# First full version of a hand-synchronised post-LN transformer block: chunked linear attention pipelined with a block-quantised FFN over five engine streams

A Trainium2 kernel in raw Bass, reviewed for correctness before it was run.

## The reference

~~~python
import numpy as np
import jax
import jax.numpy as jnp
def _softmax(x, axis=-1):
    return jax.nn.softmax(x, axis=axis)
def _gelu(x):
    return jax.nn.gelu(x, approximate=True)
def _silu(x):
    return jax.nn.silu(x)
def _sigmoid(x):
    return jax.nn.sigmoid(x)
def _layernorm(x, axis=-1, eps=1e-05):
    m = jnp.mean(x, axis=axis, keepdims=True)
    v = jnp.var(x, axis=axis, keepdims=True)
    return (x - m) / jnp.sqrt(v + eps)
def _scatter_add(tgt, idx, src, axis=0):
    return tgt.at[idx].add(src)
def _segment_sum(src, seg, n):
    return jax.ops.segment_sum(src, seg, n)
kernel_name = 'mk_seq_postln_d1_jaxref_r4_80e6c5'
def setup_inputs(seed: int=0):
    np.random.seed(seed)
    _w = jnp.asarray
    def _L0_attn_setup():
        import jax, jax.numpy as jnp
        import numpy as np
        N_EMBD = 256
        N_HEAD = 16
        HEAD_SIZE = N_EMBD // N_HEAD
        B, T = (8, 1024)
        EPS = 0.001
        key = jax.random.key(seed)
        k1, k2, k3 = jax.random.split(key, 3)
        x = jax.random.normal(k1, (B, T, N_EMBD), dtype=jnp.float32)
        Wqkv = jax.random.normal(k2, (3 * N_EMBD, N_EMBD), dtype=jnp.float32) * 0.02
        bqkv = jnp.zeros((3 * N_EMBD,), dtype=jnp.float32)
        Wproj = jax.random.normal(k3, (N_EMBD, N_EMBD), dtype=jnp.float32) * 0.02
        bproj = jnp.zeros((N_EMBD,), dtype=jnp.float32)
        scale = jnp.asarray(1.0 / np.sqrt(HEAD_SIZE), dtype=jnp.float32)
        return {'x': x, 'Wqkv': Wqkv, 'bqkv': bqkv, 'Wproj': Wproj, 'bproj': bproj, 'scale': scale}
    _L0_attn_in = _L0_attn_setup()
    def _L0_ffn_setup():
        import jax, jax.numpy as jnp
        import numpy as np
        B, S, N_EMBD = (4, 1024, 256)
        HIDDEN = 4 * N_EMBD
        M_BITS_FC = 3
        M_BITS_PROJ = 3
        BLOCK_K = 32
        def block_quant(v, m_bits, bk):
            *lead, K = v.shape
            vb = v.reshape(*lead, K // bk, bk)
            amax = jnp.max(jnp.abs(vb), axis=-1, keepdims=True)
            tiny = jnp.asarray(2.0 ** (-126), v.dtype)
            e = jnp.floor(jnp.log2(jnp.maximum(amax, tiny)))
            scale = jnp.exp2(e - m_bits)
            q = jnp.round(vb / scale) * scale
            q = vb + jax.lax.stop_gradient(q - vb)
            return q.reshape(v.shape)
        def lowprec_linear(x, w, b, m_bits, bk):
            xq = block_quant(x, m_bits, bk)
            wq = block_quant(w, m_bits, bk)
            return jnp.einsum('bsk,nk->bsn', xq, wq) + b
        key = jax.random.key(seed)
        k0, k1, k2 = jax.random.split(key, 3)
        x = jax.random.normal(k0, (B, S, N_EMBD), jnp.float32)
        w_fc = jax.random.normal(k1, (HIDDEN, N_EMBD), jnp.float32) * (1.0 / np.sqrt(N_EMBD))
        b_fc = jnp.zeros((HIDDEN,), jnp.float32)
        w_proj = jax.random.normal(k2, (N_EMBD, HIDDEN), jnp.float32) * (1.0 / np.sqrt(HIDDEN))
        b_proj = jnp.zeros((N_EMBD,), jnp.float32)
        return {'x': x, 'w_fc': w_fc, 'b_fc': b_fc, 'w_proj': w_proj, 'b_proj': b_proj}
    _L0_ffn_in = _L0_ffn_setup()
    _d = {'L0_attn_x': _L0_attn_in['x'], 'L0_attn_Wqkv': _L0_attn_in['Wqkv'], 'L0_attn_bqkv': _L0_attn_in['bqkv'], 'L0_attn_Wproj': _L0_attn_in['Wproj'], 'L0_attn_bproj': _L0_attn_in['bproj'], 'L0_attn_scale': _L0_attn_in['scale'], 'L0_ffn_w_fc': _L0_ffn_in['w_fc'], 'L0_ffn_b_fc': _L0_ffn_in['b_fc'], 'L0_ffn_w_proj': _L0_ffn_in['w_proj'], 'L0_ffn_b_proj': _L0_ffn_in['b_proj']}
    _x0 = _d['L0_attn_x']
    _d['L0_attn_x'] = jax.random.normal(jax.random.fold_in(jax.random.key(seed), 1), (2, 2048, 256), dtype=_x0.dtype)
    del _x0
    return _d
def reference(L0_attn_x, L0_attn_Wqkv, L0_attn_bqkv, L0_attn_Wproj, L0_attn_bproj, L0_attn_scale, L0_ffn_w_fc, L0_ffn_b_fc, L0_ffn_w_proj, L0_ffn_b_proj):
    def _L0_attn_ref(x, Wqkv, bqkv, Wproj, bproj, scale):
        import jax, jax.numpy as jnp
        import numpy as np
        N_EMBD = 256
        N_HEAD = 16
        HEAD_SIZE = N_EMBD // N_HEAD
        B, T = (8, 1024)
        EPS = 0.001
        Bsz, Tlen, C = x.shape
        H, D = (N_HEAD, HEAD_SIZE)
        qkv = jnp.einsum('btc,ec->bte', x, Wqkv) + bqkv
        q, k, v = jnp.split(qkv, 3, axis=-1)
        q = q.reshape(Bsz, Tlen, H, D) * scale
        k = k.reshape(Bsz, Tlen, H, D) * scale
        v = v.reshape(Bsz, Tlen, H, D)
        q = jax.nn.elu(q) + 1.0
        k = jax.nn.elu(k) + 1.0
        kv = k * v
        k_cumsum = jnp.cumsum(k, axis=1)
        kv_cumsum = jnp.cumsum(kv, axis=1)
        denom = jnp.einsum('bthd,bthd->bth', q, k_cumsum)
        denom = jnp.clip(denom, EPS, None)[..., None]
        y = q * kv_cumsum / denom
        y = y.reshape(Bsz, Tlen, C)
        return jnp.einsum('btc,ec->bte', y, Wproj) + bproj
    def _L0_ffn_ref(x, w_fc, b_fc, w_proj, b_proj):
        import jax, jax.numpy as jnp
        import numpy as np
        B, S, N_EMBD = (4, 1024, 256)
        HIDDEN = 4 * N_EMBD
        M_BITS_FC = 3
        M_BITS_PROJ = 3
        BLOCK_K = 32
        def block_quant(v, m_bits, bk):
            *lead, K = v.shape
            vb = v.reshape(*lead, K // bk, bk)
            amax = jnp.max(jnp.abs(vb), axis=-1, keepdims=True)
            tiny = jnp.asarray(2.0 ** (-126), v.dtype)
            e = jnp.floor(jnp.log2(jnp.maximum(amax, tiny)))
            scale = jnp.exp2(e - m_bits)
            q = jnp.round(vb / scale) * scale
            q = vb + jax.lax.stop_gradient(q - vb)
            return q.reshape(v.shape)
        def lowprec_linear(x, w, b, m_bits, bk):
            xq = block_quant(x, m_bits, bk)
            wq = block_quant(w, m_bits, bk)
            return jnp.einsum('bsk,nk->bsn', xq, wq) + b
        h = lowprec_linear(x, w_fc, b_fc, M_BITS_FC, BLOCK_K)
        h = jax.nn.gelu(h, approximate=False)
        return lowprec_linear(h, w_proj, b_proj, M_BITS_PROJ, BLOCK_K)
    x = L0_attn_x
    x = _layernorm(x + _L0_attn_ref(x, L0_attn_Wqkv, L0_attn_bqkv, L0_attn_Wproj, L0_attn_bproj, L0_attn_scale), axis=-1)
    x = _layernorm(x + _L0_ffn_ref(x, L0_ffn_w_fc, L0_ffn_b_fc, L0_ffn_w_proj, L0_ffn_b_proj), axis=-1)
    return x
_drawn_inputs = setup_inputs
def setup_inputs(seed=0):
    import zlib
    import numpy as np
    out = dict(_drawn_inputs(seed))
    spreads = {'L0_attn_bqkv': (0.0, 0.1),
     'L0_attn_bproj': (0.0, 0.1),
     'L0_ffn_b_fc': (0.0, 0.1),
     'L0_ffn_b_proj': (0.0, 0.1)}
    factors = {'L0_attn_Wqkv': 4.485}
    for name, (base, spread) in spreads.items():
        noise = np.random.default_rng([zlib.crc32(name.encode()), seed]).standard_normal(out[name].shape)
        drawn = base * np.exp(spread * noise) if base else spread * noise
        out[name] = jnp.asarray(drawn.astype(out[name].dtype))
    for name, factor in factors.items():
        out[name] = (out[name] * factor).astype(out[name].dtype)
    return out
~~~

## The kernel

A first version; none has passed the check yet.

The kernel computes a whole post-LN block: elu-feature linear attention with running sums, residual and layernorm, then a GELU MLP whose activations and weights are rounded per 32-element block. Eight 512-token chunks, alternating between the two batches, are software-pipelined so that attention of chunk S overlaps the FFN of chunk S-1. Cumulative sums are scans along the free axis with a carried last column, and rounding adds and subtracts a magic constant so that bf16 matmuls hold the quantised values exactly. All ordering is by explicit semaphores whose wait values are computed from the chunk number.

~~~python
from contextlib import ExitStack
import concourse.bass as bass
from concourse import mybir
F32 = mybir.dt.float32
BF16 = mybir.dt.bfloat16
U32 = mybir.dt.uint32
ALU = mybir.AluOpType
ACT = mybir.ActivationFunctionType
AX_X = mybir.AxisListType.X
P = 128
HEADS = 16
LN_EPS = 1e-5
DEN_EPS = 1e-3
BLOCK_K = 32
MANTISSA = 3
EXPONENT_BITS = 0x7F800000
TINY = 2.0 ** -126
ROUNDER = 1.5 * 2.0 ** (23 - MANTISSA)
def wait(engine, sem, value):
    if isinstance(value, int) and value <= 0:
        return
    engine.wait_ge(sem, value)
def block_kernel(nc, x, Wqkv, bqkv, Wproj, bproj, scale, w_fc, b_fc, w_pr, b_pr, out):
    BATCH, T, C = x.shape
    HID = w_fc.shape[0]
    CC = C // P
    TILES = 4
    TOK = TILES * P
    ROUNDS = T // TOK
    CHUNKS = BATCH * ROUNDS
    E = 3 * C // P
    HC = HID // P
    HALF = HID // 2
    HD = C // HEADS
    HPC = P // HD
    XB = C // BLOCK_K
    HB = HID // BLOCK_K
    assert BATCH == 2 and CC == 2 and E == 6 and HALF == 512 and TOK == 512
    x_d = x.rearrange("b (r t p) c -> b r p t c", t=TILES, p=P)
    out_d = out.rearrange("b (r t p) c -> b r p t c", t=TILES, p=P)
    with ExitStack() as ctx:
        def sb(name, shape, dt=F32):
            return ctx.enter_context(nc.sbuf_tensor(name, shape, dt))
        def bank(name):
            return ctx.enter_context(nc.psum_tensor(name, [P, 512], F32))
        def sem(name):
            return ctx.enter_context(nc.semaphore(name))
        ident = sb("ident", [P, P])
        ident16 = sb("ident16", [P, P], BF16)
        headmask = sb("headmask", [P, CC, HEADS])
        ones3 = sb("ones3", [3, P], BF16)
        minus_half = sb("minus_half", [P, TILES])
        Wqkv_sb = sb("Wqkv_sb", [P, E, C])
        WqkvT = sb("WqkvT", [P, CC, 3 * C])
        Wproj_sb = sb("Wproj_sb", [P, CC, C])
        WprojT = sb("WprojT", [P, CC, C])
        w_fc_sb = sb("w_fc_sb", [P, HC, C])
        w_fcT = sb("w_fcT", [P, CC, HID], BF16)
        w_pr_sb = sb("w_pr_sb", [P, CC, HID])
        w_prT = sb("w_prT", [P, HC, C], BF16)
        w_round = sb("w_round", [P, HC * C])
        w_q = sb("w_q", [P, HC * C], BF16)
        w_amax = sb("w_amax", [P, HC * XB])
        bqkv_sb = sb("bqkv_sb", [P, E])
        zbias = sb("zbias", [P, 4])
        zbias1 = sb("zbias1", [P, 4])
        scale_sb = sb("scale_sb", [P, 1])
        bproj_sb = sb("bproj_sb", [P, C])
        b_pr_sb = sb("b_pr_sb", [P, C])
        b_fc3 = sb("b_fc3", [3, HID])
        b_rest = sb("b_rest", [3, HID])
        b_part = sb("b_part", [3, 3, HID], BF16)
        b_rows = sb("b_rows", [3, HID], BF16)
        x_sb = sb("x_sb", [P, 2, TILES, C])
        xb = sb("xb", [P, TILES, C])
        xT = sb("xT", [P, CC, TOK])
        expz = sb("expz", [P, 4, TOK])
        qf = sb("qf", [P, CC, TOK])
        kf = sb("kf", [P, CC, TOK])
        kv = sb("kv", [P, CC, TOK])
        ksum = sb("ksum", [P, BATCH, CC, TOK])
        kvsum = sb("kvsum", [P, BATCH, CC, TOK])
        qk = sb("qk", [P, CC, TOK])
        num = sb("num", [P, CC, TOK])
        y = sb("y", [P, CC, TOK])
        ones_row = sb("ones_row", [P, TOK])
        den = sb("den", [P, TILES * HEADS])
        rec = sb("rec", [P, TILES, HEADS])
        rec_wide = sb("rec_wide", [P, TILES, C])
        r1 = sb("r1", [P, TILES, C])
        stats1 = sb("stats1", [P, TILES, 6])
        mv1 = sb("mv1", [P, TILES, 2])
        vareps1 = sb("vareps1", [P, TILES])
        rstd1 = sb("rstd1", [P, TILES])
        x1 = sb("x1", [P, TILES, C])
        xb2 = sb("xb2", [P, TILES, C])
        x_amax = sb("x_amax", [P, TILES * XB])
        x_round = sb("x_round", [P, TILES * C])
        xq = sb("xq", [P, TILES, C], BF16)
        xqT = sb("xqT", [P, CC, TOK], BF16)
        h = sb("h", [P, 2, HID])
        h_amax = sb("h_amax", [P, 2, HB])
        h_round = sb("h_round", [P, 2, HID])
        hq = sb("hq", [P, 2, HID], BF16)
        hT = sb("hT", [P, 2, HC, P], BF16)
        r2 = sb("r2", [P, TILES, C])
        stats2 = sb("stats2", [P, TILES, 6])
        mv2 = sb("mv2", [P, TILES, 2])
        vareps2 = sb("vareps2", [P, TILES])
        rstd2 = sb("rstd2", [P, TILES])
        o_sb = sb("o_sb", [P, 2, TILES, C])
        ring = [bank(f"ring{i}") for i in range(4)]
        hbank = [bank(f"hbank{i}") for i in range(2)]
        tbank = bank("tbank")
        misc = bank("misc")
        t16 = tbank[:, :].bitcast(BF16)
        down_ps = misc[:, 0:C]
        den_ps = misc[:, C:C + TILES * HEADS]
        s_x = [sem(f"x_loaded{b}") for b in range(2)]
        s_wqkv, s_wproj, s_wfc, s_wpr = sem("wqkv_loaded"), sem("wproj_loaded"), sem("wfc_loaded"), sem("wpr_loaded")
        s_bias = sem("bias_loaded")
        s_out = [sem(f"out_stored{b}") for b in range(2)]
        s_id = sem("ident_ready")
        s_const = sem("const_ready")
        s_zb = sem("zbias_ready")
        s_wT_ps = sem("weights_transposed")
        s_wT = sem("weightsT_ready")
        s_w_amax, s_w_exp, s_w_magic, s_w_round, s_wq = sem("w_amax_done"), sem("w_exponent_done"), sem("w_rounder_ready"), sem("w_rounded"), sem("w_quantised")
        s_w16_ps, s_w16 = sem("wq_transposed"), sem("wqT_ready")
        s_brow = sem("bias_rows")
        s_masks = sem("masks_ready")
        s_xT_ps = sem("xT_in_psum")
        s_xT = sem("xT_ready")
        s_qkv = sem("qkv_in_psum")
        s_z = sem("z_activated")
        s_f = sem("feature_ready")
        s_kv = sem("kv_ready")
        s_scan = sem("scan_done")
        s_qk = sem("qk_ready")
        s_num = sem("num_ready")
        s_den_ps = sem("den_in_psum")
        s_den = sem("den_clipped")
        s_rec = sem("rec_ready")
        s_recw = sem("rec_wide_ready")
        s_recb = sem("rec_broadcast")
        s_y = sem("y_ready")
        s_proj = sem("proj_in_psum")
        s_xb = sem("xb_ready")
        s_r1 = sem("residual1_ready")
        s_st1 = sem("stats1_ready")
        s_mv1 = sem("mean_var1_ready")
        s_ve1 = sem("vareps1_ready")
        s_rs1 = sem("rstd1_ready")
        s_x1 = sem("x1_ready")
        s_xamax, s_xexp, s_xmagic = sem("x_amax_done"), sem("x_exponent_done"), sem("x_rounder_ready")
        s_xround = sem("x_rounded")
        s_xb2 = sem("xb2_ready")
        s_xq = sem("xq_ready")
        s_xqT_ps, s_xqT = sem("xqT_in_psum"), sem("xqT_ready")
        s_h_ps = sem("h_in_psum")
        s_h = sem("h_ready")
        s_hamax, s_hexp, s_hmagic = sem("h_amax_done"), sem("h_exponent_done"), sem("h_rounder_ready")
        s_hround = sem("h_rounded")
        s_hq = sem("hq_ready")
        s_hT_ps, s_hT = sem("hT_in_psum"), sem("hT_ready")
        s_down = sem("down_in_psum")
        s_r2 = sem("residual2_ready")
        s_st2 = sem("stats2_ready")
        s_mv2 = sem("mean_var2_ready")
        s_ve2 = sem("vareps2_ready")
        s_rs2 = sem("rstd2_ready")
        s_o = sem("out_ready")
        block = ctx.enter_context(nc.Block())
        def run(engine, step):
            step((0, 0, 0), None)
            step((1, 1, 0), (0, 0, 0))
            with engine.Fori(0, ROUNDS - 1) as i:
                step((2 * i + 2, 0, i + 1), (2 * i + 1, 1, i))
                step((2 * i + 3, 1, i + 1), (2 * i + 2, 0, i + 1))
            step(None, (CHUNKS - 1, 1, ROUNDS - 1))
        @block.sync
        def _(sp):
            sp.dma_start(Wqkv_sb[:, :, :], Wqkv.rearrange("(e p) c -> p e c", p=P)).then_inc(s_wqkv, 16)
            sp.dma_start(x_sb[:, 0], x_d[0, 0]).then_inc(s_x[0], 16)
            sp.dma_start(x_sb[:, 1], x_d[1, 0]).then_inc(s_x[1], 16)
            sp.dma_start(w_pr_sb[:, :, :], w_pr.rearrange("(e p) c -> p e c", p=P)).then_inc(s_wpr, 16)
            def load(S, b, R):
                wait(sp, s_xT_ps, 2 * (S - 1))
                wait(sp, s_xb, S - 1)
                sp.dma_start(x_sb[:, b], x_d[b, bass.ds(R, 1)].rearrange("o p t c -> (o p) t c")).then_inc(s_x[b], 16)
            def store(S, b, R):
                wait(sp, s_o, S + 1)
                sp.dma_start(out_d[b, bass.ds(R, 1)].rearrange("o p t c -> (o p) t c"), o_sb[:, b]).then_inc(s_out[b], 16)
            with sp.Fori(0, ROUNDS - 1) as i:
                load(2 * i + 2, 0, i + 1)
                load(2 * i + 3, 1, i + 1)
                store(2 * i, 0, i)
                store(2 * i + 1, 1, i)
            store(CHUNKS - 2, 0, ROUNDS - 1)
            store(CHUNKS - 1, 1, ROUNDS - 1)
            for b in range(2):
                sp.wait_ge(s_out[b], 16 * ROUNDS)
        @block.gpsimd
        def _(pool):
            nc.gpsimd.memset(ident[:, :], 0.0).then_inc(s_id, 1)
            pool.wait_ge(s_id, 1)
            nc.gpsimd.affine_select(out=ident[:, :], in_=ident[:, :], compare_op=ALU.not_equal, fill=1.0, base=0,
                                    pattern=[[-1, P]], channel_multiplier=1).then_inc(s_id, 1)
            nc.gpsimd.memset(minus_half[:, :], -0.5).then_inc(s_const, 1)
            pool.wait_ge(s_const, 1)
            pool.dma_start(bproj_sb[:, :], bproj.rearrange("(o c) -> o c", o=1).broadcast_to([P, C])).then_inc(s_bias, 16)
            pool.dma_start(b_pr_sb[:, :], b_pr.rearrange("(o c) -> o c", o=1).broadcast_to([P, C])).then_inc(s_bias, 16)
            def add_bias(S, b, R):
                wait(pool, s_bias, 6 * 16)
                wait(pool, s_x[b], 16 * (R + 1))
                wait(pool, s_r1, 2 * S)
                nc.gpsimd.tensor_tensor(xb[:, :, :], x_sb[:, b], bproj_sb[:, :].unsqueeze(1).broadcast_to([P, TILES, C]),
                                        ALU.add).then_inc(s_xb, 1)
            def products(S, b, c):
                wait(pool, s_f, 4 * S + 2 * c + 2)
                wait(pool, s_scan, 4 * S + 2 * c + 2)
                nc.gpsimd.tensor_tensor(qk[:, c], qf[:, c], ksum[:, b, c], ALU.mult).then_inc(s_qk, 1)
                nc.gpsimd.tensor_tensor(num[:, c], qf[:, c], kvsum[:, b, c], ALU.mult).then_inc(s_num, 1)
            def rstd_1(S):
                wait(pool, s_ve1, S + 1)
                nc.gpsimd.tensor_tensor(rstd1[:, :], vareps1[:, :], minus_half[:, :], ALU.pow).then_inc(s_rs1, 1)
            def round_x(S):
                wait(pool, s_xmagic, S + 1)
                nc.gpsimd.tensor_tensor(x_round[:, :].rearrange("p (g j) -> p g j", j=BLOCK_K),
                                        x1[:, :, :].rearrange("p t (g j) -> p (t g) j", j=BLOCK_K),
                                        x_amax[:, :].unsqueeze(2).broadcast_to([P, TILES * XB, BLOCK_K]),
                                        ALU.add).then_inc(s_xround, 1)
                wait(pool, s_r2, 4 * S)
                nc.gpsimd.tensor_tensor(xb2[:, :, :], x1[:, :, :], b_pr_sb[:, :].unsqueeze(1).broadcast_to([P, TILES, C]),
                                        ALU.add).then_inc(s_xb2, 1)
            def round_h(S, t):
                wait(pool, s_hmagic, 4 * S + t + 1)
                wait(pool, s_hq, 4 * S + t - 1)
                nc.gpsimd.tensor_tensor(h_round[:, t % 2].rearrange("p (g j) -> p g j", j=BLOCK_K),
                                        h[:, t % 2].rearrange("p (g j) -> p g j", j=BLOCK_K),
                                        h_amax[:, t % 2].unsqueeze(2).broadcast_to([P, HB, BLOCK_K]),
                                        ALU.add).then_inc(s_hround, 1)
            def rstd_2(S):
                wait(pool, s_ve2, S + 1)
                nc.gpsimd.tensor_tensor(rstd2[:, :], vareps2[:, :], minus_half[:, :], ALU.pow).then_inc(s_rs2, 1)
            def round_w(n, w):
                wait(pool, s_w_magic, n + 1)
                nc.gpsimd.tensor_tensor(w_round[:, :].rearrange("p (g j) -> p g j", j=BLOCK_K), w,
                                        w_amax[:, :].unsqueeze(2).broadcast_to([P, HC * XB, BLOCK_K]),
                                        ALU.add).then_inc(s_w_round, 1)
            def step(att, ffn):
                if ffn:
                    round_x(ffn[0])
                if att:
                    add_bias(*att)
                    products(att[0], att[1], 0)
                    products(att[0], att[1], 1)
                    if ffn is None:
                        round_w(0, w_fc_sb[:, :, :].rearrange("p e (g j) -> p (e g) j", j=BLOCK_K))
                        round_w(1, w_pr_sb[:, :, :].rearrange("p e (g j) -> p (e g) j", j=BLOCK_K))
                if ffn:
                    for t in range(TILES):
                        round_h(ffn[0], t)
                if att:
                    rstd_1(att[0])
                if ffn:
                    rstd_2(ffn[0])
            run(pool, step)
        @block.scalar
        def _(act):
            act.dma_start(scale_sb[:, :], scale.rearrange("(o c) -> o c", o=1).broadcast_to([P, 1])).then_inc(s_bias, 16)
            with nc.allow_non_contiguous_dma(reason="768 biases, once"):
                act.dma_start(bqkv_sb[:, :], bqkv.rearrange("(e p) -> p e", p=P)).then_inc(s_bias, 16)
            act.dma_start(Wproj_sb[:, :, :], Wproj.rearrange("(e p) c -> p e c", p=P)).then_inc(s_wproj, 16)
            act.dma_start(w_fc_sb[:, :, :], w_fc.rearrange("(e p) c -> p e c", p=P)).then_inc(s_wfc, 16)
            act.dma_start(b_fc3[:, :], b_fc.rearrange("(o c) -> o c", o=1).broadcast_to([3, HID])).then_inc(s_bias, 32)
            act.wait_ge(s_bias, 6 * 16)
            for c in range(CC):
                act.wait_ge(s_wT_ps, c + 1)
                nc.scalar.activation(WqkvT[:, c, 0:2 * C], ring[c][:, :], ACT.Copy, scale=scale_sb[:, 0:1]).then_inc(s_wT, 1)
            act.wait_ge(s_wT_ps, 3)
            nc.scalar.copy(WqkvT[:, :, 2 * C:3 * C], ring[2][:, :].rearrange("p (c n) -> p c n", c=CC)).then_inc(s_wT, 1)
            def copy_xT(S):
                for c in range(CC):
                    wait(act, s_xT_ps, 2 * S + c + 1)
                    nc.scalar.copy(xT[:, c], ring[c][:, :]).then_inc(s_xT, 1)
            def activate(S, n):
                c, is_k = n // 2, n % 2 == 0
                row = (2 if is_k else 0) + c
                ps = ring[(2, 0, 1, 3)[n]]
                wait(act, s_qkv, 6 * S + (1, 3, 4, 6)[n])
                wait(act, s_f, 4 * (S - 1) + n + 1)
                nc.scalar.activation(expz[:, n], ps[:, :], ACT.Exp, bias=zbias[:, row:row + 1])
                nc.scalar.activation((kf if is_k else qf)[:, c], ps[:, :], ACT.Identity,
                                     bias=zbias1[:, row:row + 1]).then_inc(s_z, 1)
            def gelu(S, t):
                for half in range(2):
                    wait(act, s_h_ps, 8 * S + 2 * t + half + 1)
                    wait(act, s_hround, 4 * S + t - 1)
                    nc.scalar.activation(h[:, t % 2, half * HALF:(half + 1) * HALF], hbank[half][:, :],
                                         ACT.Gelu).then_inc(s_h, 1)
            def copy_xqT(S):
                wait(act, s_xqT_ps, S + 1)
                nc.scalar.copy(xqT[:, :, :].rearrange("p c n -> p (c n)").bitcast(U32), tbank[:, :].bitcast(U32)).then_inc(s_xqT, 1)
            def copy_hT(S, t):
                wait(act, s_hT_ps, 4 * S + t + 1)
                wait(act, s_down, 4 * S + t - 1)
                nc.scalar.copy(hT[:, t % 2].rearrange("p c n -> p (c n)").bitcast(U32), tbank[:, :].bitcast(U32)).then_inc(s_hT, 1)
            def step(att, ffn):
                if att:
                    copy_xT(att[0])
                    if ffn is None:
                        act.wait_ge(s_zb, 2)
                    for n in range(4):
                        activate(att[0], n)
                    if ffn is None:
                        act.wait_ge(s_wT_ps, 4)
                        nc.scalar.copy(WprojT[:, :, :], tbank[:, :].rearrange("p (c n) -> p c n", c=CC)).then_inc(s_wT, 1)
                        for half in range(2):
                            act.wait_ge(s_w16_ps, half + 1)
                            nc.scalar.copy(w_fcT[:, half].bitcast(U32), hbank[half][:, :].bitcast(U32)).then_inc(s_w16, 1)
                        for half in range(2):
                            act.wait_ge(s_w16_ps, half + 3)
                            nc.scalar.copy(w_prT[:, half * 4:half * 4 + 4].rearrange("p c n -> p (c n)").bitcast(U32),
                                           hbank[half][:, :].bitcast(U32)).then_inc(s_w16, 1)
                if ffn:
                    S = ffn[0]
                    copy_xqT(S)
                    gelu(S, 0)
                    gelu(S, 1)
                    copy_hT(S, 0)
                    gelu(S, 2)
                    copy_hT(S, 1)
                    gelu(S, 3)
                    copy_hT(S, 2)
                    copy_hT(S, 3)
            run(act, step)
        @block.vector
        def _(dve):
            nc.vector.memset(ones_row[:, :], 1.0)
            nc.vector.memset(ksum[:, :, :, TOK - 1:TOK], 0.0)
            nc.vector.memset(kvsum[:, :, :, TOK - 1:TOK], 0.0)
            nc.vector.memset(headmask[:, :, :], 0.0).then_inc(s_const, 1)
            nc.vector.memset(ones3[:, :], 1.0).then_inc(s_masks, 1)
            dve.wait_ge(s_id, 2)
            dve.wait_ge(s_const, 2)
            nc.vector.tensor_copy(ident16[:, :], ident[:, :]).then_inc(s_masks, 1)
            for c in range(CC):
                nc.vector.reduce_sum(headmask[:, c, HPC * c:HPC * (c + 1)],
                                     ident[:, :].rearrange("p (h d) -> p h d", d=HD), AX_X).then_inc(s_masks, 1)
            dve.wait_ge(s_bias, 6 * 16)
            nc.vector.tensor_scalar(zbias[:, :], bqkv_sb[:, 0:4], scale_sb[:, 0:1], None, ALU.mult).then_inc(s_zb, 1)
            dve.wait_ge(s_zb, 1)
            nc.vector.tensor_scalar(zbias1[:, :], zbias[:, :], 1.0, None, ALU.add).then_inc(s_zb, 1)
            def bias_rows():
                src = b_fc3
                for r in range(3):
                    nc.vector.tensor_copy(b_part[:, r], src[:, :]).then_inc(s_brow, 1)
                    dve.wait_ge(s_brow, 3 * r + 1)
                    if r < 2:
                        nc.vector.tensor_tensor(b_rest[:, :], src[:, :], b_part[:, r], ALU.subtract).then_inc(s_brow, 1)
                    if r == 0:
                        nc.vector.tensor_scalar(b_rows[:, :], b_part[:, r], ident[0:3, r:r + 1], None, ALU.mult).then_inc(s_brow, 1)
                    else:
                        nc.vector.scalar_tensor_tensor(b_rows[:, :], b_part[:, r], ident[0:3, r:r + 1], b_rows[:, :],
                                                       ALU.mult, ALU.add).then_inc(s_brow, 1)
                    dve.wait_ge(s_brow, 3 * r + 3 if r < 2 else 8)
                    src = b_rest
            def rounder(amax, s_amax, s_exp, s_magic, n):
                wait(dve, s_amax, n)
                nc.vector.tensor_scalar(amax.bitcast(U32), amax.bitcast(U32), EXPONENT_BITS, None,
                                        ALU.bitwise_and).then_inc(s_exp, 1)
                wait(dve, s_exp, n)
                nc.vector.tensor_scalar(amax, amax, TINY, ROUNDER, ALU.max, ALU.mult).then_inc(s_magic, 1)
            def quantise_w(n, w, w_sem):
                dve.wait_ge(w_sem, 16)
                nc.vector.tensor_reduce(w_amax[:, :], w, AX_X, ALU.max, apply_absolute_value=True).then_inc(s_w_amax, 1)
                rounder(w_amax[:, :], s_w_amax, s_w_exp, s_w_magic, n + 1)
                dve.wait_ge(s_w_round, n + 1)
                if n:
                    dve.wait_ge(s_w16_ps, 2)
                nc.vector.tensor_tensor(w_q[:, :].rearrange("p (g j) -> p g j", j=BLOCK_K),
                                        w_round[:, :].rearrange("p (g j) -> p g j", j=BLOCK_K),
                                        w_amax[:, :].unsqueeze(2).broadcast_to([P, HC * XB, BLOCK_K]),
                                        ALU.subtract).then_inc(s_wq, 1)
            def feature(S, n):
                c = n // 2
                dst = (kf if n % 2 == 0 else qf)[:, c]
                wait(dve, s_z, 4 * S + n + 1)
                nc.vector.scalar_tensor_tensor(dst, expz[:, n], 1.0, dst, ALU.min, ALU.max).then_inc(s_f, 1)
            def sums(S, b, c):
                wait(dve, s_qkv, 6 * S + 3 * c + 2)
                wait(dve, s_f, 4 * S + 2 * c + 1)
                nc.vector.scalar_tensor_tensor(kv[:, c], ring[(3, 2)[c]][:, :], bqkv_sb[:, 4 + c:5 + c], kf[:, c],
                                               ALU.add, ALU.mult).then_inc(s_kv, 1)
                nc.vector.tensor_tensor_scan(ksum[:, b, c], ones_row[:, :], kf[:, c], ksum[:, b, c, TOK - 1:TOK],
                                             ALU.mult, ALU.add).then_inc(s_scan, 1)
                wait(dve, s_kv, 2 * S + c + 1)
                nc.vector.tensor_tensor_scan(kvsum[:, b, c], ones_row[:, :], kv[:, c], kvsum[:, b, c, TOK - 1:TOK],
                                             ALU.mult, ALU.add).then_inc(s_scan, 1)
            def denominator(S):
                wait(dve, s_den_ps, S + 1)
                nc.vector.tensor_scalar(den[:, :], den_ps, DEN_EPS, None, ALU.max).then_inc(s_den, 1)
                wait(dve, s_den, S + 1)
                nc.vector.reciprocal(rec[:, :, :].rearrange("p t h -> p (t h)"), den[:, :]).then_inc(s_rec, 1)
                wait(dve, s_rec, S + 1)
                nc.vector.tensor_copy(rec_wide[:, :, :].rearrange("p t (h d) -> p (t h) d", d=HD),
                                      rec[:, :, :].rearrange("p t h -> p (t h)").unsqueeze(2).broadcast_to([P, TILES * HEADS, HD])).then_inc(s_recw, 1)
            def attention_out(S):
                for c in range(CC):
                    wait(dve, s_recb, 2 * S + c + 1)
                    wait(dve, s_num, 2 * S + c + 1)
                    nc.vector.tensor_tensor(y[:, c], num[:, c], ring[c][:, :], ALU.mult).then_inc(s_y, 1)
            def residual_1(S):
                wait(dve, s_xb, S + 1)
                for g in range(2):
                    wait(dve, s_proj, 2 * S + g + 1)
                    nc.vector.tensor_tensor(r1[:, 2 * g:2 * g + 2].rearrange("p t c -> p (t c)"), ring[2 + g][:, :],
                                            xb[:, 2 * g:2 * g + 2].rearrange("p t c -> p (t c)"), ALU.add).then_inc(s_r1, 1)
            def mean_var(S, r, stats, mv, vareps, s_r, n_r, s_st, s_mv, s_ve):
                wait(dve, s_r, n_r)
                for t in range(TILES):
                    last = nc.vector.bn_stats(stats[:, t], r[:, t])
                last.then_inc(s_st, 1)
                wait(dve, s_st, S + 1)
                for t in range(TILES):
                    last = nc.vector.bn_aggr(mv[:, t], stats[:, t])
                last.then_inc(s_mv, 1)
                wait(dve, s_mv, S + 1)
                nc.vector.tensor_scalar(vareps[:, :], mv[:, :, 1], LN_EPS, None, ALU.add).then_inc(s_ve, 1)
            def normalise(dst, r, mv, rstd, s_done):
                for t in range(TILES):
                    last = nc.vector.tensor_scalar(dst[:, t], r[:, t], mv[:, t, 0:1], rstd[:, t:t + 1],
                                                   ALU.subtract, ALU.mult)
                last.then_inc(s_done, 1)
            def norm_1(S):
                wait(dve, s_rs1, S + 1)
                wait(dve, s_xb2, S)
                normalise(x1, r1, mv1, rstd1, s_x1)
                wait(dve, s_x1, S + 1)
                nc.vector.tensor_reduce(x_amax[:, :], x1[:, :, :].rearrange("p t (g j) -> p (t g) j", j=BLOCK_K), AX_X,
                                        ALU.max, apply_absolute_value=True).then_inc(s_xamax, 1)
                rounder(x_amax[:, :], s_xamax, s_xexp, s_xmagic, S + 1)
            def quantise_x(S):
                wait(dve, s_xround, S + 1)
                nc.vector.tensor_tensor(xq[:, :, :].rearrange("p t (g j) -> p (t g) j", j=BLOCK_K),
                                        x_round[:, :].rearrange("p (g j) -> p g j", j=BLOCK_K),
                                        x_amax[:, :].unsqueeze(2).broadcast_to([P, TILES * XB, BLOCK_K]),
                                        ALU.subtract).then_inc(s_xq, 1)
            def h_exponents(S, t):
                wait(dve, s_h, 8 * S + 2 * t + 2)
                nc.vector.tensor_reduce(h_amax[:, t % 2], h[:, t % 2].rearrange("p (g j) -> p g j", j=BLOCK_K), AX_X,
                                        ALU.max, apply_absolute_value=True).then_inc(s_hamax, 1)
                rounder(h_amax[:, t % 2], s_hamax, s_hexp, s_hmagic, 4 * S + t + 1)
            def quantise_h(S, t):
                wait(dve, s_hround, 4 * S + t + 1)
                wait(dve, s_hT_ps, 4 * S + t - 1)
                nc.vector.tensor_tensor(hq[:, t % 2].rearrange("p (g j) -> p g j", j=BLOCK_K),
                                        h_round[:, t % 2].rearrange("p (g j) -> p g j", j=BLOCK_K),
                                        h_amax[:, t % 2].unsqueeze(2).broadcast_to([P, HB, BLOCK_K]),
                                        ALU.subtract).then_inc(s_hq, 1)
            def residual_2(S, t):
                wait(dve, s_down, 4 * S + t + 1)
                wait(dve, s_xb2, S + 1)
                nc.vector.tensor_tensor(r2[:, t], down_ps, xb2[:, t], ALU.add).then_inc(s_r2, 1)
            def norm_2(S, b, R):
                wait(dve, s_rs2, S + 1)
                wait(dve, s_out[b], 16 * R)
                normalise(o_sb[:, b], r2, mv2, rstd2, s_o)
            def step(att, ffn):
                if att:
                    S, b, _ = att
                    feature(S, 0)
                if ffn:
                    norm_1(ffn[0])
                if att:
                    sums(S, b, 0)
                    feature(S, 1)
                if ffn:
                    quantise_x(ffn[0])
                if att:
                    feature(S, 2)
                    sums(S, b, 1)
                    feature(S, 3)
                    if ffn is None:
                        quantise_w(0, w_fc_sb[:, :, :].rearrange("p e (g j) -> p (e g) j", j=BLOCK_K), s_wfc)
                        bias_rows()
                        quantise_w(1, w_pr_sb[:, :, :].rearrange("p e (g j) -> p (e g) j", j=BLOCK_K), s_wpr)
                if ffn:
                    F = ffn[0]
                    h_exponents(F, 0)
                    h_exponents(F, 1)
                    quantise_h(F, 0)
                if att:
                    denominator(S)
                if ffn:
                    h_exponents(F, 2)
                    quantise_h(F, 1)
                    residual_2(F, 0)
                if att:
                    attention_out(S)
                if ffn:
                    h_exponents(F, 3)
                    quantise_h(F, 2)
                    residual_2(F, 1)
                if att:
                    residual_1(S)
                if ffn:
                    quantise_h(F, 3)
                    residual_2(F, 2)
                if att:
                    mean_var(S, r1, stats1, mv1, vareps1, s_r1, 2 * S + 2, s_st1, s_mv1, s_ve1)
                if ffn:
                    residual_2(F, 3)
                    mean_var(F, r2, stats2, mv2, vareps2, s_r2, 4 * F + 4, s_st2, s_mv2, s_ve2)
                    norm_2(*ffn)
            run(dve, step)
        @block.tensor
        def _(pe):
            pe.wait_ge(s_id, 2)
            pe.wait_ge(s_wqkv, 16)
            for c in range(CC):
                for e in range(4):
                    last = nc.tensor.transpose(ring[c][:, e * P:(e + 1) * P], Wqkv_sb[:, e, c * P:(c + 1) * P], ident[:, :])
                last.then_inc(s_wT_ps, 1)
            for c in range(CC):
                for e in range(2):
                    last = nc.tensor.transpose(ring[2][:, c * C + e * P:c * C + (e + 1) * P],
                                               Wqkv_sb[:, 4 + e, c * P:(c + 1) * P], ident[:, :])
            last.then_inc(s_wT_ps, 1)
            def transpose_x(S, b, R):
                wait(pe, s_x[b], 16 * (R + 1))
                for c in range(CC):
                    if isinstance(S, int) and S == 0:
                        pe.wait_ge(s_wT, c + 1)
                    wait(pe, s_y, 2 * (S - 1) + c + 1)
                    for t in range(TILES):
                        last = nc.tensor.transpose(ring[c][:, t * P:(t + 1) * P], x_sb[:, b, t, c * P:(c + 1) * P], ident[:, :])
                    last.then_inc(s_xT_ps, 1)
            def project_qkv(S):
                wait(pe, s_xT, 2 * S + 2)
                uses = [(2, 2, s_r1, 2 * (S - 1) + 1), (4, 3, s_r1, 2 * (S - 1) + 2), (0, 0, None, 0),
                        (3, 1, None, 0), (5, 2, s_z, 4 * S + 1), (1, 3, s_kv, 2 * S + 1)]
                for e, n, freed, count in uses:
                    if freed is not None:
                        wait(pe, freed, count)
                    for c in range(CC):
                        last = nc.tensor.matmul(ring[n][:, :], WqkvT[:, c, e * P:(e + 1) * P], xT[:, c], start=(c == 0), stop=(c == CC - 1))
                    last.then_inc(s_qkv, 1)
            def denominators(S):
                wait(pe, s_qk, 2 * S + 2)
                wait(pe, s_den, S)
                for t in range(TILES):
                    for c in range(CC):
                        last = nc.tensor.matmul(den_ps[:, t * HEADS:(t + 1) * HEADS], qk[:, c, t * P:(t + 1) * P], headmask[:, c],
                                                start=(c == 0), stop=(c == CC - 1))
                last.then_inc(s_den_ps, 1)
            def broadcast_rec(S):
                wait(pe, s_recw, S + 1)
                for c in range(CC):
                    wait(pe, s_z, 4 * S + 2 + c)
                    for t in range(TILES):
                        last = nc.tensor.transpose(ring[c][:, t * P:(t + 1) * P],
                                                   rec_wide[:, t, c * P:(c + 1) * P], ident[:, :])
                    last.then_inc(s_recb, 1)
            def project_out(S):
                wait(pe, s_y, 2 * S + 2)
                for g in range(2):
                    wait(pe, (s_kv, s_z)[g], (2 * S + 2, 4 * S + 4)[g])
                    for t in (2 * g, 2 * g + 1):
                        for c in range(CC):
                            last = nc.tensor.matmul(ring[2 + g][:, (t % 2) * C:(t % 2 + 1) * C], y[:, c, t * P:(t + 1) * P],
                                                    WprojT[:, c], start=(c == 0), stop=(c == CC - 1))
                    last.then_inc(s_proj, 1)
            def transpose_xq(S):
                wait(pe, s_xq, S + 1)
                wait(pe, s_hT, 4 * S)
                for c in range(CC):
                    for t in range(TILES):
                        last = nc.tensor.transpose(t16[:, c * TOK + t * P:c * TOK + (t + 1) * P], xq[:, t, c * P:(c + 1) * P], ident16[:, :])
                last.then_inc(s_xqT_ps, 1)
            def up(S, t):
                if t == 0:
                    wait(pe, s_xqT, S + 1)
                for half in range(2):
                    wait(pe, s_h, 8 * S + 2 * t + half - 1)
                    cols = slice(half * HALF, (half + 1) * HALF)
                    nc.tensor.matmul(hbank[half][:, :], ones3[:, :], b_rows[:, cols], start=True, stop=False)
                    for c in range(CC):
                        last = nc.tensor.matmul(hbank[half][:, :], xqT[:, c, t * P:(t + 1) * P], w_fcT[:, c, cols],
                                                start=False, stop=(c == CC - 1))
                    last.then_inc(s_h_ps, 1)
            def transpose_hq(S, t):
                wait(pe, s_hq, 4 * S + t + 1)
                wait(pe, s_hT, 4 * S + t)
                for c in range(HC):
                    last = nc.tensor.transpose(t16[:, c * P:(c + 1) * P], hq[:, t % 2, c * P:(c + 1) * P], ident16[:, :])
                last.then_inc(s_hT_ps, 1)
            def down(S, t):
                wait(pe, s_hT, 4 * S + t + 1)
                wait(pe, s_r2, 4 * S + t)
                for c in range(HC):
                    last = nc.tensor.matmul(down_ps, hT[:, t % 2, c], w_prT[:, c], start=(c == 0), stop=(c == HC - 1))
                last.then_inc(s_down, 1)
            def prepare_ffn_weights():
                pe.wait_ge(s_wq, 1)
                for c in range(CC):
                    ps = hbank[c][:, :].bitcast(BF16)
                    for e in range(HC):
                        last = nc.tensor.transpose(ps[:, e * P:(e + 1) * P], w_q[:, e * C + c * P:e * C + (c + 1) * P], ident16[:, :])
                    last.then_inc(s_w16_ps, 1)
                pe.wait_ge(s_wq, 2)
                for half in range(2):
                    pe.wait_ge(s_w16, half + 1)
                    ps = hbank[half][:, :].bitcast(BF16)
                    for n in range(4):
                        for e in range(CC):
                            hc = half * 4 + n
                            last = nc.tensor.transpose(ps[:, n * C + e * P:n * C + (e + 1) * P], w_q[:, e * HID + hc * P:e * HID + (hc + 1) * P], ident16[:, :])
                    last.then_inc(s_w16_ps, 1)
            def step(att, ffn):
                if att:
                    S = att[0]
                    transpose_x(*att)
                    if ffn is None:
                        pe.wait_ge(s_wT, 3)
                    project_qkv(S)
                    if ffn is None:
                        pe.wait_ge(s_wproj, 16)
                        for c in range(CC):
                            for e in range(CC):
                                last = nc.tensor.transpose(tbank[:, c * C + e * P:c * C + (e + 1) * P], Wproj_sb[:, e, c * P:(c + 1) * P], ident[:, :])
                        last.then_inc(s_wT_ps, 1)
                        pe.wait_ge(s_masks, 4)
                        prepare_ffn_weights()
                        pe.wait_ge(s_wT, 4)
                if ffn:
                    F = ffn[0]
                    transpose_xq(F)
                    up(F, 0)
                    up(F, 1)
                    transpose_hq(F, 0)
                    up(F, 2)
                if att:
                    denominators(S)
                if ffn:
                    down(F, 0)
                    transpose_hq(F, 1)
                    up(F, 3)
                if att:
                    broadcast_rec(S)
                if ffn:
                    down(F, 1)
                    transpose_hq(F, 2)
                if att:
                    project_out(S)
                if ffn:
                    down(F, 2)
                    transpose_hq(F, 3)
                    down(F, 3)
                if att and not ffn:
                    pe.wait_ge(s_w16, 4)
                    pe.wait_ge(s_brow, 8)
            run(pe, step)
_INS = ['L0_attn_x', 'L0_attn_Wqkv', 'L0_attn_bqkv', 'L0_attn_Wproj', 'L0_attn_bproj', 'L0_attn_scale',
        'L0_ffn_w_fc', 'L0_ffn_b_fc', 'L0_ffn_w_proj', 'L0_ffn_b_proj']
def kernel(**inputs):
    import numpy as _np
    import concourse.bacc as _bacc
    from concourse import mybir as _mybir
    from concourse.bass_utils import run_bass_kernel_spmd as _run
    nc = _bacc.Bacc("TRN2", target_bir_lowering=False, num_devices=1)
    arrays, args = {}, []
    for name in _INS:
        a = _np.ascontiguousarray(inputs[name])
        if a.ndim == 0:
            a = a.reshape(1)
        arrays[f"in_{name}_dram"] = a
        args.append(nc.dram_tensor(f"in_{name}_dram", a.shape, _mybir.dt.from_np(a.dtype), kind="ExternalInput").ap())
    shape = inputs['L0_attn_x'].shape
    args.append(nc.dram_tensor("out_dram", shape, _mybir.dt.float32, kind="ExternalOutput").ap())
    block_kernel(nc, *args)
    r = _run(nc, [arrays], core_ids=[0])
    return r.results[0]["out_dram"]
~~~

## The check

The check is the build for the chip, then a run in the instruction-level simulator with its race detector on. The run must end, and the outputs must be finite and agree with the reference within bounds. The ways it can end:

A. it passes
B. a data race: two accesses to the same memory (SBUF, PSUM or DRAM) that nothing orders, a PSUM bank conflict among them
C. a semaphore race: a wait that different increments can meet, or an increment or clear that is not ordered with a wait and can change what the wait sees
D. deadlock or hang: instructions wait on each other for ever, whether the build finds the cycle, the simulator stops, or the run times out
E. NaN or inf turns up in an output or on the way
F. wrong values: finite, but they differ from the reference by more than the check allows
G. a read of memory that was never written or still holds another tile's data, or an access out of bounds
H. the build refuses the kernel: no space, an operand or instruction that the hardware rules do not allow, or a check of the builder such as low-precision accumulation
I. the chip stops the program with an error

## The review, before the run

**Capacity.** The SBUF tensors total about 199 KiB per partition, under the 208 KiB usable. PSUM uses exactly eight banks. There are fewer semaphores than the 256 on the core, of which some are reserved.

**Semaphores with several producers.** Almost every semaphore has one in-order producer. Two do not.
- `s_bias` receives five DMAs: 16+16 from Pool and 16+16+32 from ACT. That is 96, and every wait asks for `6 * 16`, the full total, so it is unambiguous.
- `s_const` receives +1 from Pool (`memset(minus_half...).then_inc(s_const, 1)`) and +1 from DVE (`memset(headmask...).then_inc(s_const, 1)`). Nothing orders the two increments. DVE waits for 2, which is sound. Pool runs `pool.wait_ge(s_const, 1)`, which either increment can meet, so it does not prove that Pool's own memset finished.

The data happens to be safe. `rstd_1` reads `minus_half` only after `s_ve1`, and DVE reaches that only past its own `s_const >= 2`. The wait itself remains ambiguous, and it sits in the first instructions of the run.

**PSUM banks.**
- `ring[0..3]`: each reuse waits on its last reader (`s_y`, `s_xT`, `s_r1`, `s_z`, `s_kv`, and `s_wT` in step 0). The `uses` table and the `(1, 3, 4, 6)` counts agree.
- `hbank`: `8*S + 2*t + half - 1` is exactly the previous tile's GELU of that half. Safe.
- `tbank`: guarded by `s_hT`, and by `s_xqT` through `up(F, 0)`. Safe.
- `misc` holds both `down_ps` (columns 0:256) and `den_ps` (256:320). PE issues `denominators(S)` and then `down(F, 0)`, which waits only for `s_hT >= 4F+1` and `s_r2 >= 4F`. DVE's `tensor_scalar(den, den_ps, ...)` starts on `s_den_ps`. Nothing makes `down(F, 0)` wait for `s_den >= S+1`.
  - PE can therefore write the bank while DVE reads it. The bytes are disjoint, but the Trainium skill's PSUM page counts any two engines on one bank and quadrant as a collision.
  - It first arises in step (1, 0), well after the `s_const` wait.

**SBUF reuse.**
- `x_sb`: the reload waits for both the transposes and `s_xb`. Safe.
- `kf`/`qf`: rewritten after `s_qkv`, which follows `s_r1` and, through `attention_out`, `s_num`. Safe.
- `h`, `h_round`, `hq`, `hT`: the `t-1` counts name the use two tiles back. Safe.
- `xb2`, `x1`, `x_round`, `rec_wide`, `y`, `o_sb`: each has a direct or transitive wait. Safe.
- Scan carries: seeded by memset, and later ordered through the product and output waits. Safe.

**Deadlock.** Step 0, step (1, 0), the loop body and the drain were traced in each engine's program order, and no cycle appeared. In particular, SP's loads for trip i+1 wait for the transposes and the `s_xb` of earlier chunks, and stand behind the stores of trip i in program order.

**Indices and uninitialised reads.** Weight transposes, `headmask`, bias rows and the `b_rows` counts (1, 3, 4, 6, 7, 8) are right. Every tensor is written before it is read.

**Numerics.** `min(exp z, 1) max (z+1)` equals elu+1. The magic constant has an ulp of 2^(e-3), as required. One doubt is `nc.scalar.copy` on bf16 pairs viewed as `U32`. ScalarE computes in fp32, so if the copy converts integers the low bits of the low half-word can be lost. That would only show in a final comparison.

**Build.** `ALU.pow` on GpSimd, the increment of 32 on a DMA and register-valued waits are unusual, but nothing here clearly forbids them.

**Least trust:** `pool.wait_ge(s_const, 1)`, a threshold that two unordered engines can each reach. The `misc` bank comes second. Separate semaphores for `minus_half` and `headmask`, plus a wait on `s_den >= S+1` in front of the first `down`, would close both.

Chances: A 6%, B 29%, C 46%, D 2%, E 1%, F 8%, G 1%, H 6%, I 1%.

Forecast: C.

## The result

The version failed with a semaphore race.

~~~text
SemaphoreRace: Pool (I-116) waits for semaphore $110 const_ready >= 1, which can be met by DVE (I-660) (incremented it to 1) and also by Pool (I-114) (incremented it to 2): on hardware the wait may pass after either.
~~~

## The repair

A later version passed the same check. Against the failing version:

~~~diff
--- before.py
+++ after.py
@@ -36,6 +36,7 @@
     XB = C // BLOCK_K
     HB = HID // BLOCK_K
     assert BATCH == 2 and CC == 2 and E == 6 and HALF == 512 and TOK == 512
+    BIAS_LOADS = 5
     x_d = x.rearrange("b (r t p) c -> b r p t c", t=TILES, p=P)
     out_d = out.rearrange("b (r t p) c -> b r p t c", t=TILES, p=P)
     with ExitStack() as ctx:
@@ -89,7 +90,8 @@
         rec_wide = sb("rec_wide", [P, TILES, C])
         r1 = sb("r1", [P, TILES, C])
         stats1 = sb("stats1", [P, TILES, 6])
-        mv1 = sb("mv1", [P, TILES, 2])
+        mv1 = sb("mv1", [P, 4, TILES])
+        mean1 = sb("mean1", [P, TILES])
         vareps1 = sb("vareps1", [P, TILES])
         rstd1 = sb("rstd1", [P, TILES])
         x1 = sb("x1", [P, TILES, C])
@@ -105,7 +107,8 @@
         hT = sb("hT", [P, 2, HC, P], BF16)
         r2 = sb("r2", [P, TILES, C])
         stats2 = sb("stats2", [P, TILES, 6])
-        mv2 = sb("mv2", [P, TILES, 2])
+        mv2 = sb("mv2", [P, 4, TILES])
+        mean2 = sb("mean2", [P, TILES])
         vareps2 = sb("vareps2", [P, TILES])
         rstd2 = sb("rstd2", [P, TILES])
         o_sb = sb("o_sb", [P, 2, TILES, C])
@@ -121,7 +124,8 @@
         s_bias = sem("bias_loaded")
         s_out = [sem(f"out_stored{b}") for b in range(2)]
         s_id = sem("ident_ready")
-        s_const = sem("const_ready")
+        s_half = sem("minus_half_ready")
+        s_zero = sem("zeros_ready")
         s_zb = sem("zbias_ready")
         s_wT_ps = sem("weights_transposed")
         s_wT = sem("weightsT_ready")
@@ -206,12 +210,10 @@
             pool.wait_ge(s_id, 1)
             nc.gpsimd.affine_select(out=ident[:, :], in_=ident[:, :], compare_op=ALU.not_equal, fill=1.0, base=0,
                                     pattern=[[-1, P]], channel_multiplier=1).then_inc(s_id, 1)
-            nc.gpsimd.memset(minus_half[:, :], -0.5).then_inc(s_const, 1)
-            pool.wait_ge(s_const, 1)
-            pool.dma_start(bproj_sb[:, :], bproj.rearrange("(o c) -> o c", o=1).broadcast_to([P, C])).then_inc(s_bias, 16)
-            pool.dma_start(b_pr_sb[:, :], b_pr.rearrange("(o c) -> o c", o=1).broadcast_to([P, C])).then_inc(s_bias, 16)
+            nc.gpsimd.memset(minus_half[:, :], -0.5).then_inc(s_half, 1)
+            pool.wait_ge(s_half, 1)
             def add_bias(S, b, R):
-                wait(pool, s_bias, 6 * 16)
+                wait(pool, s_bias, BIAS_LOADS * 16)
                 wait(pool, s_x[b], 16 * (R + 1))
                 wait(pool, s_r1, 2 * S)
                 nc.gpsimd.tensor_tensor(xb[:, :, :], x_sb[:, b], bproj_sb[:, :].unsqueeze(1).broadcast_to([P, TILES, C]),
@@ -273,8 +275,10 @@
                 act.dma_start(bqkv_sb[:, :], bqkv.rearrange("(e p) -> p e", p=P)).then_inc(s_bias, 16)
             act.dma_start(Wproj_sb[:, :, :], Wproj.rearrange("(e p) c -> p e c", p=P)).then_inc(s_wproj, 16)
             act.dma_start(w_fc_sb[:, :, :], w_fc.rearrange("(e p) c -> p e c", p=P)).then_inc(s_wfc, 16)
-            act.dma_start(b_fc3[:, :], b_fc.rearrange("(o c) -> o c", o=1).broadcast_to([3, HID])).then_inc(s_bias, 32)
-            act.wait_ge(s_bias, 6 * 16)
+            act.dma_start(b_fc3[:, :], b_fc.rearrange("(o c) -> o c", o=1).broadcast_to([3, HID])).then_inc(s_bias, 16)
+            act.dma_start(bproj_sb[:, :], bproj.rearrange("(o c) -> o c", o=1).broadcast_to([P, C])).then_inc(s_bias, 16)
+            act.dma_start(b_pr_sb[:, :], b_pr.rearrange("(o c) -> o c", o=1).broadcast_to([P, C])).then_inc(s_bias, 16)
+            act.wait_ge(s_bias, BIAS_LOADS * 16)
             for c in range(CC):
                 act.wait_ge(s_wT_ps, c + 1)
                 nc.scalar.activation(WqkvT[:, c, 0:2 * C], ring[c][:, :], ACT.Copy, scale=scale_sb[:, 0:1]).then_inc(s_wT, 1)
@@ -340,15 +344,15 @@
             nc.vector.memset(ones_row[:, :], 1.0)
             nc.vector.memset(ksum[:, :, :, TOK - 1:TOK], 0.0)
             nc.vector.memset(kvsum[:, :, :, TOK - 1:TOK], 0.0)
-            nc.vector.memset(headmask[:, :, :], 0.0).then_inc(s_const, 1)
+            nc.vector.memset(headmask[:, :, :], 0.0).then_inc(s_zero, 1)
             nc.vector.memset(ones3[:, :], 1.0).then_inc(s_masks, 1)
             dve.wait_ge(s_id, 2)
-            dve.wait_ge(s_const, 2)
+            dve.wait_ge(s_zero, 1)
             nc.vector.tensor_copy(ident16[:, :], ident[:, :]).then_inc(s_masks, 1)
             for c in range(CC):
                 nc.vector.reduce_sum(headmask[:, c, HPC * c:HPC * (c + 1)],
                                      ident[:, :].rearrange("p (h d) -> p h d", d=HD), AX_X).then_inc(s_masks, 1)
-            dve.wait_ge(s_bias, 6 * 16)
+            dve.wait_ge(s_bias, BIAS_LOADS * 16)
             nc.vector.tensor_scalar(zbias[:, :], bqkv_sb[:, 0:4], scale_sb[:, 0:1], None, ALU.mult).then_inc(s_zb, 1)
             dve.wait_ge(s_zb, 1)
             nc.vector.tensor_scalar(zbias1[:, :], zbias[:, :], 1.0, None, ALU.add).then_inc(s_zb, 1)
@@ -417,26 +421,30 @@
                     wait(dve, s_proj, 2 * S + g + 1)
                     nc.vector.tensor_tensor(r1[:, 2 * g:2 * g + 2].rearrange("p t c -> p (t c)"), ring[2 + g][:, :],
                                             xb[:, 2 * g:2 * g + 2].rearrange("p t c -> p (t c)"), ALU.add).then_inc(s_r1, 1)
-            def mean_var(S, r, stats, mv, vareps, s_r, n_r, s_st, s_mv, s_ve):
+            def mean_var(S, r, stats, mv, mean, vareps, s_r, n_r, s_st, s_mv, s_ve):
                 wait(dve, s_r, n_r)
                 for t in range(TILES):
                     last = nc.vector.bn_stats(stats[:, t], r[:, t])
                 last.then_inc(s_st, 1)
                 wait(dve, s_st, S + 1)
+                mean_e, m2_e, mean_o, m2_o = (stats[:, :, n] for n in (1, 2, 4, 5))
+                nc.vector.tensor_tensor(mv[:, 0], mean_e, mean_o, ALU.add)
+                nc.vector.tensor_tensor(mv[:, 1], mean_e, mean_o, ALU.subtract)
+                nc.vector.scalar_tensor_tensor(mv[:, 2], m2_e, C * LN_EPS, m2_o, ALU.add, ALU.add).then_inc(s_mv, 1)
+                wait(dve, s_mv, 2 * S + 1)
+                nc.vector.tensor_scalar(mean[:, :], mv[:, 0], 0.5, None, ALU.mult)
+                nc.vector.scalar_tensor_tensor(mv[:, 3], mv[:, 1], 0.25, mv[:, 1], ALU.mult, ALU.mult).then_inc(s_mv, 1)
+                wait(dve, s_mv, 2 * S + 2)
+                nc.vector.scalar_tensor_tensor(vareps[:, :], mv[:, 2], 1.0 / C, mv[:, 3], ALU.mult, ALU.add).then_inc(s_ve, 1)
+            def normalise(dst, r, mean, rstd, s_done):
                 for t in range(TILES):
-                    last = nc.vector.bn_aggr(mv[:, t], stats[:, t])
-                last.then_inc(s_mv, 1)
-                wait(dve, s_mv, S + 1)
-                nc.vector.tensor_scalar(vareps[:, :], mv[:, :, 1], LN_EPS, None, ALU.add).then_inc(s_ve, 1)
-            def normalise(dst, r, mv, rstd, s_done):
-                for t in range(TILES):
-                    last = nc.vector.tensor_scalar(dst[:, t], r[:, t], mv[:, t, 0:1], rstd[:, t:t + 1],
+                    last = nc.vector.tensor_scalar(dst[:, t], r[:, t], mean[:, t:t + 1], rstd[:, t:t + 1],
                                                    ALU.subtract, ALU.mult)
                 last.then_inc(s_done, 1)
             def norm_1(S):
                 wait(dve, s_rs1, S + 1)
                 wait(dve, s_xb2, S)
-                normalise(x1, r1, mv1, rstd1, s_x1)
+                normalise(x1, r1, mean1, rstd1, s_x1)
                 wait(dve, s_x1, S + 1)
                 nc.vector.tensor_reduce(x_amax[:, :], x1[:, :, :].rearrange("p t (g j) -> p (t g) j", j=BLOCK_K), AX_X,
                                         ALU.max, apply_absolute_value=True).then_inc(s_xamax, 1)
@@ -466,7 +474,7 @@
             def norm_2(S, b, R):
                 wait(dve, s_rs2, S + 1)
                 wait(dve, s_out[b], 16 * R)
-                normalise(o_sb[:, b], r2, mv2, rstd2, s_o)
+                normalise(o_sb[:, b], r2, mean2, rstd2, s_o)
             def step(att, ffn):
                 if att:
                     S, b, _ = att
@@ -509,10 +517,10 @@
                     quantise_h(F, 3)
                     residual_2(F, 2)
                 if att:
-                    mean_var(S, r1, stats1, mv1, vareps1, s_r1, 2 * S + 2, s_st1, s_mv1, s_ve1)
+                    mean_var(S, r1, stats1, mv1, mean1, vareps1, s_r1, 2 * S + 2, s_st1, s_mv1, s_ve1)
                 if ffn:
                     residual_2(F, 3)
-                    mean_var(F, r2, stats2, mv2, vareps2, s_r2, 4 * F + 4, s_st2, s_mv2, s_ve2)
+                    mean_var(F, r2, stats2, mv2, mean2, vareps2, s_r2, 4 * F + 4, s_st2, s_mv2, s_ve2)
                     norm_2(*ffn)
             run(dve, step)
         @block.tensor
@@ -547,9 +555,9 @@
                     for c in range(CC):
                         last = nc.tensor.matmul(ring[n][:, :], WqkvT[:, c, e * P:(e + 1) * P], xT[:, c], start=(c == 0), stop=(c == CC - 1))
                     last.then_inc(s_qkv, 1)
-            def denominators(S):
+            def denominators(S, F):
                 wait(pe, s_qk, 2 * S + 2)
-                wait(pe, s_den, S)
+                wait(pe, s_r2, 4 * F)
                 for t in range(TILES):
                     for c in range(CC):
                         last = nc.tensor.matmul(den_ps[:, t * HEADS:(t + 1) * HEADS], qk[:, c, t * P:(t + 1) * P], headmask[:, c],
@@ -596,9 +604,11 @@
                 for c in range(HC):
                     last = nc.tensor.transpose(t16[:, c * P:(c + 1) * P], hq[:, t % 2, c * P:(c + 1) * P], ident16[:, :])
                 last.then_inc(s_hT_ps, 1)
-            def down(S, t):
+            def down(S, t, chunks_of_den):
                 wait(pe, s_hT, 4 * S + t + 1)
                 wait(pe, s_r2, 4 * S + t)
+                if t == 0:
+                    wait(pe, s_den, chunks_of_den)
                 for c in range(HC):
                     last = nc.tensor.matmul(down_ps, hT[:, t % 2, c], w_prT[:, c], start=(c == 0), stop=(c == HC - 1))
                 last.then_inc(s_down, 1)
@@ -642,22 +652,22 @@
                     transpose_hq(F, 0)
                     up(F, 2)
                 if att:
-                    denominators(S)
-                if ffn:
-                    down(F, 0)
+                    denominators(S, ffn[0] if ffn else 0)
+                if ffn:
+                    down(F, 0, att[0] + 1 if att else CHUNKS)
                     transpose_hq(F, 1)
                     up(F, 3)
                 if att:
                     broadcast_rec(S)
                 if ffn:
-                    down(F, 1)
+                    down(F, 1, 0)
                     transpose_hq(F, 2)
                 if att:
                     project_out(S)
                 if ffn:
-                    down(F, 2)
+                    down(F, 2, 0)
                     transpose_hq(F, 3)
-                    down(F, 3)
+                    down(F, 3, 0)
                 if att and not ffn:
                     pe.wait_ge(s_w16, 4)
                     pe.wait_ge(s_brow, 8)
~~~

## Which parts matter

Each of these was run through the same check:

- only the part of the repair at lines 39 to 108 (from `x_d = x.rearrange("b (r t p) c -> b r p t c", t=TILES, p=P)`) of the failing version: was refused by the build ("AssertionError: bn_aggr output free size must be 2, got 4 /   line 520, in _: run(dve, step) /   line 178, in run: step((0, 0, 0), None)")
- the repair without its part at lines 426 to 469 (from `for t in range(TILES):`) of the failing version: was refused by the build ("AssertionError: bn_aggr output free size must be 2, got 4 /   line 521, in _: run(dve, step) /   line 179, in run: step((0, 0, 0), None)")

## Why

**The lines.** `s_const` is raised by two engines.
- Pool: `nc.gpsimd.memset(minus_half[:, :], -0.5).then_inc(s_const, 1)`, followed at once by `pool.wait_ge(s_const, 1)`.
- DVE: `nc.vector.memset(headmask[:, :, :], 0.0).then_inc(s_const, 1)`.

Nothing orders these two increments.

**How the message comes about.** The Pool wait is meant to say that Pool's own memset has finished. Its threshold is 1, and the semaphore ends at 2.

Pool reaches its increment only after `memset(ident...)`, `pool.wait_ge(s_id, 1)` and the `affine_select`. DVE reaches its increment after three other memsets and no wait. In the run DVE raised the semaphore to 1 and Pool raised it to 2, as the message states. DVE's increment alone therefore satisfies the Pool wait while Pool's memset may still be running. In the other order, Pool's increment would satisfy it.

DVE's own `dve.wait_ge(s_const, 2)` is different. The total is 2, so it needs both increments and proves both memsets done. The message names only the Pool wait.

**What removes it.** The repair drops `s_const` and declares `s_half` and `s_zero`.
- Pool raises and waits on `s_half` alone: `pool.wait_ge(s_half, 1)`.
- DVE raises and waits on `s_zero` alone: `dve.wait_ge(s_zero, 1)`.

Each semaphore then has one increment and one producer, so a wait for 1 has one meaning. This is a cure of the ambiguity. DVE loses its proof that `minus_half` is written, but it never reads that buffer. Pool, which does, now has its own proof.

**What is unrelated to the message.**
- The bias loads. The two on Pool move to ACT, where the other three already were, the 32 becomes 16, and the waits become `BIAS_LOADS * 16`. In the failing version the five increments sum to 96 and every wait asks for 96.
- The layernorm statistics. `bn_aggr` gives way to explicit arithmetic, with new `mv1`/`mv2` shapes and new `mean1`/`mean2`.
- The `misc` bank. `down` gains `wait(pe, s_den, chunks_of_den)` at t = 0, and `denominators` now waits on `s_r2`. This closes an ordering that the failing version lacked: no wait held `down(F, 0)` until DVE had read `den_ps` in the same bank. It is a separate matter from `s_const`.

**What the partial runs decide.** Both were refused with "bn_aggr output free size must be 2, got 4". They show only that the new `mv` shapes do not build with the old `bn_aggr` call. Neither tests the semaphore split.

**What stays open.** By the code, the split alone answers the reported fault, but it was not run by itself. Whether the check would then have stopped at the `misc` bank, the bias loads or the statistics is not shown. That a fault hid in any of the three is likewise not shown by a run.

## On a chip

By the code, this early pass would do no harm to data: after the Pool wait come two bias DMAs that do not touch `minus_half`, and its first reader, `rstd_1`, waits for `s_ve1`, which DVE raises only after passing its own wait for `s_const >= 2`. On a chip the wait could pass early, as the tool message says, but only the checker objects to this instance. No chip run is shown.

## The review in hindsight

The review was right in both letter and place. The deciding step was to list every semaphore with more than one producer and compare each threshold with the total. By this comparison alone `s_bias` passed, because every wait asks for the full 96. `s_const` failed because Pool asks for 1 out of 2, "which either increment can meet". It also worked out that the data was safe, and still forecast the race.

Its second suspicion, the missing `s_den` wait in front of `down(F, 0)`, matches a wait that the repair adds, though no run shows the check reporting it.

Two doubts are closed as far as this check goes, though not for a chip, by the later version, which passed with these lines unchanged: the `U32` copies on ScalarE and `ALU.pow` on GpSimd.

One gap is real. The review says nothing of `bn_stats` and `bn_aggr`, the part that the repair rewrites most. No run shows a fault there, so this is missing coverage, not a proven miss.

## What to carry to other kernels

For each semaphore, list every instruction that increments it and the engine it sits on. If unordered engines share it, a wait for less than the full total may not say which producer has finished, and here the checker refused such a wait although, by the code, the data was safe. Here a wait for 1 out of 2 was reported, and the repaired version that passed gives each of these two producers its own semaphore. When a repair has several parts, tie to the message those that touch the named semaphore or order its increments, and leave the others open unless a run isolates them.
